# A change to a kernel

A Trainium2 kernel in Tile for eight cores. Each change is traced through the code before it is run; then its result is given, and at the end why.

## The inputs

From the reference program:

~~~python
kernel_name = 'mk_adj_resnorm_d2_adj_64_ac3c1c'
~~~

The reference program's inputs, by name, type and shape, before any split over the cores:

~~~text
x: bfloat16 [4096, 64]
adj: bfloat16 [4096, 4096]
L0_gnn_W1: bfloat16 [64, 64]
L0_gnn_wih1: bfloat16 [192, 64]
L0_gnn_whh1: bfloat16 [192, 64]
L0_gnn_bih1: bfloat16 [192]
L0_gnn_bhh1: bfloat16 [192]
L0_gnn_W2: bfloat16 [64, 64]
L0_gnn_wih2: bfloat16 [192, 64]
L0_gnn_whh2: bfloat16 [192, 64]
L0_gnn_bih2: bfloat16 [192]
L0_gnn_bhh2: bfloat16 [192]
L1_gnn_weight: bfloat16 [64, 64]
L1_gnn_bias: bfloat16 [64]
~~~

## The kernel

This version passes the check below.

~~~python
from concourse import mybir
import concourse.bass as bass
BF = mybir.dt.bfloat16
F32 = mybir.dt.float32
I16 = mybir.dt.int16
ALU = mybir.AluOpType
ACTF = mybir.ActivationFunctionType
GROUP = [list(range(8))]
W_SHIFT = float(2 ** 27)
EPS = 1e-5
def input_shard_spec():
    return {"adj": (("core_a", "core_b", "hbm"), None)}
def kernel(tc, ins, outs):
    nc = tc.nc
    ET = mybir.EngineType
    adj, x, out = ins["adj"], ins["x"], outs[0]
    with tc.sbuf_pool(name="cst", bufs=1) as cst, \
         tc.sbuf_pool(name="big", bufs=1) as big, \
         tc.sbuf_pool(name="wrk", bufs=2) as wrk, \
         tc.psum_pool(name="psw", bufs=3) as psw, \
         tc.psum_pool(name="psg", bufs=2) as psg, \
         tc.psum_pool(name="psr", bufs=2) as psr, \
         tc.psum_pool(name="psm", bufs=1) as psm, \
         tc.manual_schedule(engines={ET.PE, ET.DVE, ET.Activation, ET.Pool, ET.SP}):
        halves = [slice(0, 64), slice(64, 128)]
        qs = [slice(0, 128), slice(128, 256)]
        adjT = [big.tile([128, 4, 512], BF, name=f"adjT{g}") for g in range(8)]
        wT = [big.tile([128, 4, 512], I16, name=f"wT{g}") for g in range(8)]
        xn = {}
        xown = cst.tile([128, 4, 64], BF, name="xown")
        ident = cst.tile([128, 128], BF, name="ident")
        mw = cst.tile([128, 128], BF, name="mw")
        nw = cst.tile([128, 512], BF, name="nw")
        ones1 = cst.tile([1, 256], BF, name="ones1")
        epst = cst.tile([128, 1], F32, name="epst")
        nident = cst.tile([128, 128], BF, name="nident")
        cmat = cst.tile([64, 64], BF, name="cmat")
        bih = [cst.tile([1, 3, 64], BF, name=f"bih{l}") for l in range(2)]
        bhh = [cst.tile([1, 3, 64], BF, name=f"bhh{l}") for l in range(2)]
        brow = [cst.tile([1, 4, 2, 64], BF, name=f"brow{l}") for l in range(2)]
        wg = cst.tile([64, 64], BF, name="wg")
        obias = cst.tile([1, 64], BF, name="obias")
        wl = [cst.tile([64, 64], BF, name=f"Wn{l}") for l in range(2)]
        wih_n = [cst.tile([64, 3, 64], BF, name=f"wihn{l}") for l in range(2)]
        whh_n = [cst.tile([64, 3, 64], BF, name=f"whhn{l}") for l in range(2)]
        fih = [cst.tile([128, 3, 128], BF, name=f"fih{l}") for l in range(2)]
        whh = [cst.tile([128, 3, 128], BF, name=f"whh{l}") for l in range(2)]
        ry = cst.tile([128, 2, 128], BF, name="ry")
        xT = cst.tile([128, 256], BF, name="xT")
        h1T = cst.tile([128, 256], BF, name="h1T")
        hall = [big.tile([128, 8, 2, 64], BF, name=f"hall{q}") for q in range(2)]
        sall = [big.tile([128, 8, 2, 64], BF, name=f"sall{q}") for q in range(2)]
        gat = [big.tile([128, 8, 64], BF, name=f"gat{b}") for b in range(4)]
        def load_x(g):
            xn[g] = wrk.tile([128, 4, 64], BF, name="xn", bufs=3)
            nc.gpsimd.dma_start(out=xn[g][:], in_=x[512 * g:512 * g + 512, :].rearrange("(c p) f -> p c f", p=128))
        def g0(name, l):
            return ins[f"L0_gnn_{name}{l + 1}"]
        def load_bias(e, t, name, l):
            e.dma_start(out=t[l][:], in_=g0(name, l)[:].rearrange("(o k g) -> o k g", o=1, k=3))
        def load_adj(e, g):
            e.dma_start_transpose(out=adjT[g][:], in_=adj[:, 512 * g:512 * (g + 1)])
        def load_w(e, t, name, l):
            e.dma_start(out=t[l][:], in_=g0(name, l)[:, :].rearrange("(k g) d -> g k d", k=3))
        def w_gnn(e, l):
            e.dma_start(out=wl[l][:], in_=g0("W", l)[:, :])
            load_w(e, wih_n, "wih", l)
            load_w(e, whh_n, "whh", l)
        nc.scalar.preload_act_table(ACTF.Tanh)
        load_adj(nc.sync, 7)
        load_adj(nc.sync, 6)
        load_adj(nc.sync, 5)
        w_gnn(nc.scalar, 0)
        load_bias(nc.scalar, bih, "bih", 0)
        load_bias(nc.scalar, bhh, "bhh", 0)
        for g in (4, 3, 2, 1, 0):
            load_adj(nc.sync, g)
        load_x(7)
        nc.vector.memset(mw[:], -128.0)
        nc.vector.memset(ident[:], 0.0)
        nc.vector.memset(nw[:], -128.0)
        nc.vector.memset(ones1[:], 1.0)
        nc.vector.memset(epst[:], EPS)
        for t in (*fih, *whh, ry):
            nc.vector.memset(t[:], 0.0)
        nc.gpsimd.affine_select(out=mw[:], in_=mw[:], compare_op=ALU.is_gt, fill=0.0, base=0,
                                pattern=[[-1, 128]], channel_multiplier=1)
        nc.gpsimd.affine_select(out=mw[:], in_=mw[:], compare_op=ALU.not_equal, fill=12800.0, base=0,
                                pattern=[[-1, 128]], channel_multiplier=1)
        load_x(6)
        nc.gpsimd.affine_select(out=ident[:], in_=ident[:], compare_op=ALU.not_equal, fill=1.0, base=0,
                                pattern=[[-1, 128]], channel_multiplier=1)
        pid = nc.gpsimd.partition_id()
        nc.gpsimd.dma_start(out=xown[:], in_=x[bass.ds(pid * 512, 512), :].rearrange("(b p) f -> p b f", p=128))
        load_x(5)
        nc.gpsimd.tensor_scalar(nident[:], ident[:], -1.0, None, op0=ALU.mult)
        nc.gpsimd.tensor_scalar(cmat[:], ident[0:64, 0:64], -1.0 / 64, None, op0=ALU.add)
        def scale_whh(l):
            nc.gpsimd.tensor_scalar(whh_n[l][:, 2, :], whh_n[l][:, 2, :], 0.5, None, op0=ALU.mult)
        def load_late(g):
            if g >= 3:
                load_x(g - 3)
            if g == 7:
                nc.gpsimd.dma_start(out=wl[1][:], in_=g0("W", 1)[:, :])
            if g == 6:
                load_w(nc.gpsimd, wih_n, "wih", 1)
            if g == 5:
                load_w(nc.gpsimd, whh_n, "whh", 1)
                load_bias(nc.gpsimd, bih, "bih", 1)
            if g == 4:
                load_bias(nc.gpsimd, bhh, "bhh", 1)
                nc.gpsimd.dma_start(out=wg[:], in_=ins["L1_gnn_weight"][:, :])
            if g == 3:
                nc.gpsimd.dma_start(out=obias[:], in_=ins["L1_gnn_bias"][:].rearrange("(o g) -> o g", o=1))
                scale_whh(1)
                prep_bias(1)
                for s in halves:
                    nc.gpsimd.tensor_copy(ry[s, 1, s], cmat[:])
        def prep_bias(l):
            def dup(k0, k1):
                return brow[l][:, k0:k1, :, :]
            def two(ap):
                return ap.unsqueeze(2).to_broadcast([1, ap.shape[1], 2, 64])
            nc.gpsimd.tensor_tensor(dup(0, 2), two(bih[l][:, 0:2, :]), two(bhh[l][:, 0:2, :]), op=ALU.add)
            nc.gpsimd.tensor_scalar(dup(3, 4), two(bhh[l][:, 2:3, :]), 0.5, None, op0=ALU.mult)
            nc.gpsimd.tensor_tensor(dup(2, 3), two(bih[l][:, 2:3, :]), dup(3, 4), op=ALU.add)
        def prep_layer(l):
            wt_ps = psr.tile([64, 4, 64], BF, name="wt_ps", tag="r")
            nc.tensor.transpose(wt_ps[:, 0, :], wl[l][:], ident[0:64, 0:64])
            for k in range(3):
                nc.tensor.transpose(wt_ps[:, 1 + k, :], wih_n[l][:, k, :], ident[0:64, 0:64])
            wt = wrk.tile([64, 4, 64], BF, name="wt")
            nc.scalar.copy(wt[:], wt_ps[:])
            h_ps = psr.tile([128, 3, 64], BF, name="h_ps", tag="r")
            for s in halves:
                for k in range(3):
                    nc.tensor.transpose(h_ps[s, k, :], whh_n[l][:, k, :], ident[0:64, 0:64])
            for s in halves:
                nc.scalar.copy(whh[l][s, :, s], h_ps[s, :, :])
            yield
            f_ps = psr.tile([128, 3, 64], F32, name="f_ps", tag="r")
            for s in halves:
                nc.tensor.matmul(f_ps[s, :, :], wt[:, 0, :], wt[:, 1:4, :], start=True, stop=True)
            for s in halves:
                nc.scalar.copy(fih[l][s, :, s], f_ps[s, :, :])
            yield
        def prep_x():
            x_ps = psr.tile([128, 2, 128], BF, name="x_ps", tag="r")
            for b in range(4):
                nc.tensor.transpose(x_ps[halves[b // 2], b % 2, :], xown[:, b, :], ident[:])
            nc.scalar.copy(xT[:], x_ps[:].rearrange("p q i -> p (q i)"))
            yield
        def prep_ry():
            cw_ps = psr.tile([128, 64], F32, name="cw_ps", tag="r")
            for s in halves:
                nc.tensor.matmul(cw_ps[s, :], cmat[:], wg[:], start=True, stop=True)
            for s in halves:
                nc.scalar.activation(ry[s, 0, s], cw_ps[s, :], ACTF.Copy, scale=W_SHIFT)
            yield
        mask, runs = {}, {31: None}
        def w_mask(g):
            mask[g] = wrk.tile([128, 4, 512], BF, name="mask", bufs=3)
            nc.vector.tensor_scalar(mask[g][:], adjT[g][:], 0.0, None, op0=ALU.not_equal)
        def w_runs(hi, lo):
            for c in range(hi, lo - 1, -1):
                m = mask[c // 4][:, c % 4, :]
                if c == 31:
                    runs[30] = m
                elif c > 0:
                    r = wrk.tile([128, 512], BF, name="run", bufs=10)
                    for q in range(2):
                        nc.vector.tensor_tensor(r[:, 256 * q:256 * q + 256], runs[c][:, 256 * q:256 * q + 256], m[:, 256 * q:256 * q + 256], op=ALU.add)
                    runs[c - 1] = r[:]
        w_todo = list(range(31, -1, -1))
        w_open = []
        def w_mm(n, pool=None, tag="w"):
            for _ in range(n):
                c = w_todo.pop(0)
                pw = (pool or psw).tile([128, 512], F32, name="pw", tag=tag)
                nc.tensor.matmul(pw[:], mw[:], mask[c // 4][:, c % 4, :], start=True, stop=(runs[c] is None))
                if runs[c] is not None:
                    nc.tensor.matmul(pw[:], nw[:, 0:128], runs[c], start=False, stop=True)
                w_open.append((c, pw))
        def w_ev(engines):
            for e in engines:
                c, pw = w_open.pop(0)
                dst = wT[c // 4][:, c % 4, :]
                if e == "A":
                    nc.scalar.activation(dst, pw[:], ACTF.Relu)
                else:
                    nc.vector.tensor_scalar(dst, pw[:], 0.0, None, op0=ALU.max)
        def fill(n):
            for _ in range(n):
                w_mm(1)
                w_ev("A")
        def step(mp, lhs, c, first):
            for h in range(2):
                nc.tensor.matmul(mp[halves[h], :], lhs, adjT[c // 4][:, c % 4, 256 * h:256 * h + 256], start=first, stop=False,
                                 skip_group_check=True)
        def step_q(mp, lhs, c, q, last):
            for h in range(2):
                o = 256 * h + 128 * q
                nc.tensor.matmul(mp[halves[h], qs[q]], lhs, adjT[c // 4][:, c % 4, o:o + 128], start=False, stop=last,
                                 skip_group_check=True)
        hn, gp = [None, None], [None, None]
        def gates_u(l, uT):
            hn_ps = psr.tile([128, 256], F32, name="hn_ps", tag="r")
            nc.tensor.matmul(hn_ps[:], whh[l][:, 2, :], uT[:], start=True, stop=False)
            nc.tensor.matmul(hn_ps[:], brow[l][:, 3, :, :].rearrange("o a b -> o (a b)"), ones1[:], start=False, stop=True)
            hn[l] = cst.tile([128, 256], BF, name=f"hn{l}")
            nc.scalar.copy(hn[l][:], hn_ps[:])
            yield
            gp[l] = []
            for q in range(2):
                t = psg.tile([128, 3, 128], F32, name="gp", tag="g")
                for k in range(3):
                    nc.tensor.matmul(t[:, k, :], whh[l][:, k, :], uT[:, qs[q]], start=(k == 0), stop=False, skip_group_check=True)
                for k in range(3):
                    nc.tensor.matmul(t[:, k, :], brow[l][:, k, :, :].rearrange("o a b -> o (a b)"), ones1[:, 0:128], start=False, stop=False,
                                     skip_group_check=True)
                gp[l].append(t)
                yield
        def gru(l, mp, uT, hook):
            st = [{}, {}]
            g, hs = gp[l], hn[l]
            def tile(q, name):
                st[q][name] = t = wrk.tile([128, 128], BF, name=f"{name}{q}")
                return t[:]
            def act(q, k):
                nc.scalar.activation(tile(q, "rzn"[k]), g[q][:, k, :], ACTF.Tanh, scale=0.5 if k < 2 else 1.0)
            def th(q):
                nc.vector.tensor_tensor(tile(q, "th"), st[q]["r"][:], hs[:, qs[q]], op=ALU.mult)
                nc.tensor.matmul(g[q][:, 2, :], ident[:], st[q]["th"][:], start=False, stop=True, skip_group_check=True)
            def zpart(q):
                nza, z = tile(q, "nza"), st[q]["z"][:]
                nc.vector.tensor_scalar(nza, z, -0.5, -0.5, op0=ALU.mult, op1=ALU.add)
                nc.vector.tensor_scalar(tile(q, "zb"), z, -0.5, 0.5, op0=ALU.mult, op1=ALU.add)
                nc.vector.tensor_tensor(nza, nza, uT[:, qs[q]], op=ALU.mult)
                if l == 1:
                    nc.vector.tensor_tensor(tile(q, "xz"), xT[:, qs[q]], nza, op=ALU.subtract)
            def npart(q):
                v = tile(q, "v")
                nc.vector.tensor_tensor(v, st[q]["n"][:], st[q]["zb"][:], op=ALU.mult)
                if l == 1:
                    nc.vector.tensor_tensor(v, v, st[q]["nza"][:], op=ALU.max)
                rows = psr.tile([128, 128 if l == 0 else 256], F32, name="rows", tag="r")
                first, mat0, mat1 = ("nza", nident[:], ident[:]) if l == 0 else ("xz", ryf, ryf)
                nc.tensor.matmul(rows[:], st[q][first][:], mat0, start=True, stop=False)
                nc.tensor.matmul(rows[:], v, mat1, start=False, stop=True)
                st[q]["rows"] = rows
            for q in range(2):
                nc.vector.tensor_copy(tile(q, "a"), mp[:, qs[q]])
            for q in range(2):
                for k in range(3):
                    nc.tensor.matmul(g[q][:, k, :], fih[l][:, k, :], st[q]["a"][:], start=False, stop=(k < 2), skip_group_check=True)
            hook(0)
            act(0, 0)
            act(0, 1)
            th(0)
            act(1, 0)
            zpart(0)
            act(1, 1)
            th(1)
            act(0, 2)
            act(1, 2)
            if l == 1:
                nc.scalar.preload_act_table(ACTF.Sqrt)
            npart(0)
            hook(1)
            zpart(1)
            npart(1)
            hook(2)
            return st
        ryf = ry[:].rearrange("p a b -> p (a b)")
        mp1 = psm.tile([128, 256], F32, name="mp", tag="mp")
        warm = psr.tile([128, 512], F32, name="warm", tag="r")
        for _ in range(7):
            nc.tensor.matmul(warm[:], nw[:, 0:128], nw[:], start=True, stop=True)
        scale_whh(0)
        prep_bias(0)
        stages = []
        w_load = {7: 3, 6: 3, 5: 3, 4: 3, 3: 3, 2: 3, 1: 2, 0: 0}
        def stage(n=1):
            for _ in range(n):
                while stages and next(stages[0], "end") == "end":
                    stages.pop(0)
        for g in range(7, -1, -1):
            w_mask(g)
            if g > 0:
                for c in range(4 * g + 3, 4 * g - 1, -1):
                    step(mp1, xn[g][:, c % 4, :], c, c == 31)
                w_runs(4 * g + 3, 4 * g)
            else:
                for q in range(2):
                    for c in range(3, -1, -1):
                        step_q(mp1, xn[g][:, c % 4, :], c, q, c == 0)
            load_late(g)
            if g == 7:
                stages += [prep_layer(0)]
            if g == 5:
                stages += [prep_x(), gates_u(0, xT)]
            if g == 2:
                stages += [prep_layer(1), prep_ry()]
            for _ in range(w_load[g]):
                fill(1)
                stage()
        fin = [wrk.tile([128, 64], BF, name=f"fin{b}") for b in range(4)]
        with tc.collective(replica_groups=GROUP, shared_outs=[t[:] for t in (*hall, *sall, *gat)], sems=8) as cc:
            def send(dst, src, i, pat):
                inc = cc.remote_dma_broadcast_einops(dst[:], src[:], remote_sem=cc.sems[i], repeat=pat)
                cc.wait_inc(cc.sems[i], inc, acquire=[dst[:]])
            st = gru(0, mp1, xT, lambda i: w_mm(1))
            for q in range(2):
                snd = wrk.tile([128, 2, 64], BF, name=f"send1{q}")
                nc.scalar.activation(snd[:].rearrange("p h f -> p (h f)"), st[q]["rows"][:], ACTF.Relu)
                send(hall[q], snd, q, "R p h f -> S p R h f")
            for q in range(2):
                nc.vector.tensor_tensor(h1T[:, qs[q]], st[q]["v"][:], st[q]["nza"][:], op=ALU.subtract)
            nc.vector.tensor_scalar(h1T[:], h1T[:], 0.0, None, op0=ALU.max)
            w_ev("AAD")
            while stages:
                stage()
            stages += [gates_u(1, h1T)]
            w_runs(3, 1)
            for _ in range(3):
                fill(1)
                stage()
            stage(2)
            mp2 = psm.tile([128, 256], F32, name="mp", tag="mp")
            for r in range(8):
                for h in range(2):
                    step(mp2, hall[0][:, r, h, :], 4 * r + 2 * h, r + h == 0)
            for q in range(2):
                for r in range(8):
                    for h in range(2):
                        step_q(mp2, hall[1][:, r, h, :], 4 * r + 2 * h + 1, q, r + h == 8)
            x1 = [wrk.tile([128, 2, 64], BF, name=f"x1{q}") for q in range(2)]
            st = gru(1, mp2, h1T, lambda i: w_mm(1))
            w_mm(2, psg, "g")
            for q in range(2):
                yr = st[q]["rows"][:].rearrange("p (a h f) -> p a h f", a=2, h=2)
                bs = wrk.tile([128, 2, 6], F32, name="bs2")
                mv = wrk.tile([128, 2, 2], F32, name="mv2")
                for h in range(2):
                    nc.vector.bn_stats(bs[:, h, :], yr[:, 1, h, :])
                for h in range(2):
                    nc.vector.bn_aggr(mv[:, h, :], bs[:, h, :])
                rs = wrk.tile([128, 2], F32, name="rs")
                nc.scalar.activation(rs[:], mv[:, :, 1], ACTF.Sqrt, bias=epst[:])
                nc.vector.reciprocal(rs[:], rs[:])
                rsb = rs[:].unsqueeze(2).to_broadcast([128, 2, 64])
                snd = wrk.tile([128, 2, 64], BF, name=f"send2{q}")
                nc.vector.tensor_tensor(snd[:], yr[:, 0, :, :], rsb, op=ALU.mult)
                send(sall[q], snd, 2 + q, "R p h f -> S p R h f")
                nc.vector.tensor_tensor(x1[q][:], yr[:, 1, :, :], rsb, op=ALU.mult)
                w_ev("AA")
            fill(len(w_todo))
            w_ev("DA"[:len(w_open)])
            assert not w_open and not w_todo
            po = [psw.tile([128, 64], F32, name="po", tag="w") for b in range(3)] + [psm.tile([128, 64], F32, name="po", tag="mp")]
            for b in range(4):
                nc.tensor.matmul(po[b][:], ones1[:, 0:128], obias[:], start=True, stop=False)
            def l3(b, q):
                for r in range(8):
                    for h in range(2):
                        nc.tensor.matmul(po[b][:], wT[r][:, 2 * h + q, 128 * b:128 * b + 128].bitcast(BF), sall[q][:, r, h, :],
                                         start=False, stop=(q == 1 and r + h == 8))
            for b in range(4):
                l3(b, 0)
            for b in range(4):
                nc.tensor.matmul(po[b][:], ident[:], x1[b % 2][:, b // 2, :], start=False, stop=False)
            for b in range(4):
                l3(b, 1)
                bs = wrk.tile([128, 6], F32, name="bs")
                nc.vector.bn_stats(bs[:], po[b][:])
                mv = wrk.tile([128, 2], F32, name="mv")
                nc.vector.bn_aggr(mv[:], bs[:])
                rs1 = wrk.tile([128, 1], F32, name="rs1")
                nc.scalar.activation(rs1[:], mv[:, 1:2], ACTF.Sqrt, bias=epst[:])
                nc.vector.reciprocal(rs1[:], rs1[:])
                nc.vector.tensor_scalar(fin[b][:], po[b][:], mv[:, 0:1], rs1[:], op0=ALU.subtract, op1=ALU.mult)
                send(gat[b], fin[b], 4 + b, "R p f -> S p R f")
        ov = out[:, :].rearrange("(r b p) f -> b p r f", r=8, b=4)
        for b in range(4):
            (nc.sync if b % 2 == 0 else nc.scalar).dma_start(out=ov[b], in_=gat[b][:])
~~~

## The check

Each version is built for the chip and then run in the instruction-level simulator with its race detector on. The run must end, and the outputs must be finite and agree with the reference within bounds. A version can fail by a data race, a semaphore race, a deadlock, NaN or inf, wrong values, a read of memory that it has not written, or a refusal by the build. The simulator fills memory that was never written with NaN and refuses most reads of bytes that still belong to an earlier tile. Tile gives a tile its slot at its first write; tiles of one tag take their slots in the order in which the code first writes them, while other ready work may be reordered; a deadlock over slots is found when the kernel is built.

## Change 1, to the kernel above

~~~diff
--- before.py
+++ after.py
@@ -31,13 +31,17 @@
         ident = cst.tile([128, 128], BF, name="ident")
         mw = cst.tile([128, 128], BF, name="mw")
         nw = cst.tile([128, 512], BF, name="nw")
-        ones1 = cst.tile([1, 256], BF, name="ones1")
+        pat = cst.tile([3, 3, 256], BF, name="pat")
+        bsc = cst.tile([3, 1], F32, name="bsc")
+        mhalf = cst.tile([128, 2], F32, name="mhalf")
+        ones1 = cst.tile([1, 128], BF, name="ones1")
         epst = cst.tile([128, 1], F32, name="epst")
         nident = cst.tile([128, 128], BF, name="nident")
         cmat = cst.tile([64, 64], BF, name="cmat")
-        bih = [cst.tile([1, 3, 64], BF, name=f"bih{l}") for l in range(2)]
-        bhh = [cst.tile([1, 3, 64], BF, name=f"bhh{l}") for l in range(2)]
-        brow = [cst.tile([1, 4, 2, 64], BF, name=f"brow{l}") for l in range(2)]
+        bih = [cst.tile([3, 64], BF, name=f"bih{l}") for l in range(2)]
+        bhh = [cst.tile([3, 64], BF, name=f"bhh{l}") for l in range(2)]
+        bhs = [cst.tile([3, 2, 64], BF, name=f"bhs{l}") for l in range(2)]
+        brow = [cst.tile([3, 2, 64], BF, name=f"brow{l}") for l in range(2)]
         wg = cst.tile([64, 64], BF, name="wg")
         obias = cst.tile([1, 64], BF, name="obias")
         wl = [cst.tile([64, 64], BF, name=f"Wn{l}") for l in range(2)]
@@ -57,7 +61,7 @@
         def g0(name, l):
             return ins[f"L0_gnn_{name}{l + 1}"]
         def load_bias(e, t, name, l):
-            e.dma_start(out=t[l][:], in_=g0(name, l)[:].rearrange("(o k g) -> o k g", o=1, k=3))
+            e.dma_start(out=t[l][:], in_=g0(name, l)[:].rearrange("(k g) -> k g", k=3))
         def load_adj(e, g):
             e.dma_start_transpose(out=adjT[g][:], in_=adj[:, 512 * g:512 * (g + 1)])
         def load_w(e, t, name, l):
@@ -80,6 +84,9 @@
         nc.vector.memset(ident[:], 0.0)
         nc.vector.memset(nw[:], -128.0)
         nc.vector.memset(ones1[:], 1.0)
+        nc.vector.memset(mhalf[:], -0.5)
+        nc.vector.memset(pat[:], 1.0)
+        nc.vector.memset(bsc[:], 1.0)
         nc.vector.memset(epst[:], EPS)
         for t in (*fih, *whh, ry):
             nc.vector.memset(t[:], 0.0)
@@ -93,10 +100,14 @@
         pid = nc.gpsimd.partition_id()
         nc.gpsimd.dma_start(out=xown[:], in_=x[bass.ds(pid * 512, 512), :].rearrange("(b p) f -> p b f", p=128))
         load_x(5)
+        nc.gpsimd.affine_select(out=pat[:], in_=pat[:], compare_op=ALU.is_equal, fill=0.0, base=0,
+                                pattern=[[-1, 3], [0, 256]], channel_multiplier=1)
+        nc.gpsimd.affine_select(out=bsc[:], in_=bsc[:], compare_op=ALU.not_equal, fill=0.5, base=-2,
+                                pattern=[[0, 1]], channel_multiplier=1)
         nc.gpsimd.tensor_scalar(nident[:], ident[:], -1.0, None, op0=ALU.mult)
         nc.gpsimd.tensor_scalar(cmat[:], ident[0:64, 0:64], -1.0 / 64, None, op0=ALU.add)
         def scale_whh(l):
-            nc.gpsimd.tensor_scalar(whh_n[l][:, 2, :], whh_n[l][:, 2, :], 0.5, None, op0=ALU.mult)
+            nc.vector.tensor_scalar(whh_n[l][:, 2, :], whh_n[l][:, 2, :], 0.5, None, op0=ALU.mult)
         def load_late(g):
             if g >= 3:
                 load_x(g - 3)
@@ -112,18 +123,13 @@
                 nc.gpsimd.dma_start(out=wg[:], in_=ins["L1_gnn_weight"][:, :])
             if g == 3:
                 nc.gpsimd.dma_start(out=obias[:], in_=ins["L1_gnn_bias"][:].rearrange("(o g) -> o g", o=1))
-                scale_whh(1)
                 prep_bias(1)
                 for s in halves:
                     nc.gpsimd.tensor_copy(ry[s, 1, s], cmat[:])
         def prep_bias(l):
-            def dup(k0, k1):
-                return brow[l][:, k0:k1, :, :]
-            def two(ap):
-                return ap.unsqueeze(2).to_broadcast([1, ap.shape[1], 2, 64])
-            nc.gpsimd.tensor_tensor(dup(0, 2), two(bih[l][:, 0:2, :]), two(bhh[l][:, 0:2, :]), op=ALU.add)
-            nc.gpsimd.tensor_scalar(dup(3, 4), two(bhh[l][:, 2:3, :]), 0.5, None, op0=ALU.mult)
-            nc.gpsimd.tensor_tensor(dup(2, 3), two(bih[l][:, 2:3, :]), dup(3, 4), op=ALU.add)
+            two = bhh[l][:].unsqueeze(1).to_broadcast([3, 2, 64])
+            nc.gpsimd.tensor_scalar(bhs[l][:], two, bsc[:], None, op0=ALU.mult)
+            nc.gpsimd.tensor_tensor(brow[l][:], bih[l][:].unsqueeze(1).to_broadcast([3, 2, 64]), bhs[l][:], op=ALU.add)
         def prep_layer(l):
             wt_ps = psr.tile([64, 4, 64], BF, name="wt_ps", tag="r")
             nc.tensor.transpose(wt_ps[:, 0, :], wl[l][:], ident[0:64, 0:64])
@@ -206,7 +212,7 @@
         def gates_u(l, uT):
             hn_ps = psr.tile([128, 256], F32, name="hn_ps", tag="r")
             nc.tensor.matmul(hn_ps[:], whh[l][:, 2, :], uT[:], start=True, stop=False)
-            nc.tensor.matmul(hn_ps[:], brow[l][:, 3, :, :].rearrange("o a b -> o (a b)"), ones1[:], start=False, stop=True)
+            nc.tensor.matmul(hn_ps[:], bhs[l][:].rearrange("k a b -> k (a b)"), pat[:, 2, :], start=False, stop=True)
             hn[l] = cst.tile([128, 256], BF, name=f"hn{l}")
             nc.scalar.copy(hn[l][:], hn_ps[:])
             yield
@@ -215,9 +221,8 @@
                 t = psg.tile([128, 3, 128], F32, name="gp", tag="g")
                 for k in range(3):
                     nc.tensor.matmul(t[:, k, :], whh[l][:, k, :], uT[:, qs[q]], start=(k == 0), stop=False, skip_group_check=True)
-                for k in range(3):
-                    nc.tensor.matmul(t[:, k, :], brow[l][:, k, :, :].rearrange("o a b -> o (a b)"), ones1[:, 0:128], start=False, stop=False,
-                                     skip_group_check=True)
+                nc.tensor.matmul(t[:], brow[l][:].rearrange("k a b -> k (a b)"), pat[:, :, 0:128], start=False, stop=False,
+                                 skip_group_check=True)
                 gp[l].append(t)
                 yield
         def gru(l, mp, uT, hook):
@@ -263,8 +268,6 @@
             th(1)
             act(0, 2)
             act(1, 2)
-            if l == 1:
-                nc.scalar.preload_act_table(ACTF.Sqrt)
             npart(0)
             hook(1)
             zpart(1)
@@ -276,16 +279,19 @@
         warm = psr.tile([128, 512], F32, name="warm", tag="r")
         for _ in range(7):
             nc.tensor.matmul(warm[:], nw[:, 0:128], nw[:], start=True, stop=True)
-        scale_whh(0)
         prep_bias(0)
         stages = []
-        w_load = {7: 3, 6: 3, 5: 3, 4: 3, 3: 3, 2: 3, 1: 2, 0: 0}
+        w_load = {7: 4, 6: 4, 5: 3, 4: 2, 3: 2, 2: 2, 1: 0, 0: 0}
         def stage(n=1):
             for _ in range(n):
                 while stages and next(stages[0], "end") == "end":
                     stages.pop(0)
         for g in range(7, -1, -1):
             w_mask(g)
+            if g == 7:
+                scale_whh(0)
+            if g == 1:
+                scale_whh(1)
             if g > 0:
                 for c in range(4 * g + 3, 4 * g - 1, -1):
                     step(mp1, xn[g][:, c % 4, :], c, c == 31)
@@ -298,9 +304,9 @@
             if g == 7:
                 stages += [prep_layer(0)]
             if g == 5:
-                stages += [prep_x(), gates_u(0, xT)]
-            if g == 2:
-                stages += [prep_layer(1), prep_ry()]
+                stages += [prep_x()]
+            if g == 4:
+                stages += [gates_u(0, xT)]
             for _ in range(w_load[g]):
                 fill(1)
                 stage()
@@ -318,11 +324,10 @@
                 nc.vector.tensor_tensor(h1T[:, qs[q]], st[q]["v"][:], st[q]["nza"][:], op=ALU.subtract)
             nc.vector.tensor_scalar(h1T[:], h1T[:], 0.0, None, op0=ALU.max)
             w_ev("AAD")
-            while stages:
-                stage()
-            stages += [gates_u(1, h1T)]
+            stages += [prep_layer(1), prep_ry(), gates_u(1, h1T)]
             w_runs(3, 1)
-            for _ in range(3):
+            stage(3)
+            for _ in range(2):
                 fill(1)
                 stage()
             stage(2)
@@ -336,6 +341,7 @@
                         step_q(mp2, hall[1][:, r, h, :], 4 * r + 2 * h + 1, q, r + h == 8)
             x1 = [wrk.tile([128, 2, 64], BF, name=f"x1{q}") for q in range(2)]
             st = gru(1, mp2, h1T, lambda i: w_mm(1))
+            w_ev("AA")
             w_mm(2, psg, "g")
             for q in range(2):
                 yr = st[q]["rows"][:].rearrange("p (a h f) -> p a h f", a=2, h=2)
@@ -346,40 +352,49 @@
                 for h in range(2):
                     nc.vector.bn_aggr(mv[:, h, :], bs[:, h, :])
                 rs = wrk.tile([128, 2], F32, name="rs")
-                nc.scalar.activation(rs[:], mv[:, :, 1], ACTF.Sqrt, bias=epst[:])
-                nc.vector.reciprocal(rs[:], rs[:])
+                nc.vector.tensor_scalar(rs[:], mv[:, :, 1], EPS, None, op0=ALU.add)
+                nc.gpsimd.tensor_tensor(rs[:], rs[:], mhalf[:], op=ALU.pow)
                 rsb = rs[:].unsqueeze(2).to_broadcast([128, 2, 64])
                 snd = wrk.tile([128, 2, 64], BF, name=f"send2{q}")
                 nc.vector.tensor_tensor(snd[:], yr[:, 0, :, :], rsb, op=ALU.mult)
                 send(sall[q], snd, 2 + q, "R p h f -> S p R h f")
                 nc.vector.tensor_tensor(x1[q][:], yr[:, 1, :, :], rsb, op=ALU.mult)
-                w_ev("AA")
-            fill(len(w_todo))
-            w_ev("DA"[:len(w_open)])
-            assert not w_open and not w_todo
-            po = [psw.tile([128, 64], F32, name="po", tag="w") for b in range(3)] + [psm.tile([128, 64], F32, name="po", tag="mp")]
+                w_ev("AA" if q == 0 else "A")
+                w_mm(2 if q == 0 else 3)
+            w_ev("DAADA"[:len(w_open)])
+            nc.scalar.preload_act_table(ACTF.Sqrt)
+            assert not w_open and not w_todo, (w_open, w_todo)
+            po = [psg.tile([128, 64], F32, name="po", tag="g") for b in range(2)] + [psm.tile([128, 64], F32, name="po", tag="mp")]
+            po += [psw.tile([128, 64], F32, name="po", tag="w")]
             for b in range(4):
-                nc.tensor.matmul(po[b][:], ones1[:, 0:128], obias[:], start=True, stop=False)
+                nc.tensor.matmul(po[b][:], ones1[:], obias[:], start=True, stop=False)
             def l3(b, q):
-                for r in range(8):
+                for r in range(7, -1, -1):
                     for h in range(2):
                         nc.tensor.matmul(po[b][:], wT[r][:, 2 * h + q, 128 * b:128 * b + 128].bitcast(BF), sall[q][:, r, h, :],
-                                         start=False, stop=(q == 1 and r + h == 8))
+                                         start=False, stop=(q == 1 and r == 0 and h == 1))
             for b in range(4):
                 l3(b, 0)
             for b in range(4):
                 nc.tensor.matmul(po[b][:], ident[:], x1[b % 2][:, b // 2, :], start=False, stop=False)
+            fs = []
+            def finish(b):
+                mv, rs1 = fs[b]
+                nc.vector.reciprocal(rs1[:], rs1[:])
+                nc.vector.tensor_scalar(fin[b][:], po[b][:], mv[:, 0:1], rs1[:], op0=ALU.subtract, op1=ALU.mult)
+                send(gat[b], fin[b], 4 + b, "R p f -> S p R f")
             for b in range(4):
                 l3(b, 1)
                 bs = wrk.tile([128, 6], F32, name="bs")
                 nc.vector.bn_stats(bs[:], po[b][:])
-                mv = wrk.tile([128, 2], F32, name="mv")
+                mv = wrk.tile([128, 2], F32, name=f"mv{b}")
                 nc.vector.bn_aggr(mv[:], bs[:])
-                rs1 = wrk.tile([128, 1], F32, name="rs1")
+                rs1 = wrk.tile([128, 1], F32, name=f"rs1{b}")
                 nc.scalar.activation(rs1[:], mv[:, 1:2], ACTF.Sqrt, bias=epst[:])
-                nc.vector.reciprocal(rs1[:], rs1[:])
-                nc.vector.tensor_scalar(fin[b][:], po[b][:], mv[:, 0:1], rs1[:], op0=ALU.subtract, op1=ALU.mult)
-                send(gat[b], fin[b], 4 + b, "R p f -> S p R f")
+                fs.append((mv, rs1))
+                if b > 0:
+                    finish(b - 1)
+            finish(3)
         ov = out[:, :].rearrange("(r b p) f -> b p r f", r=8, b=4)
         for b in range(4):
             (nc.sync if b % 2 == 0 else nc.scalar).dma_start(out=ov[b], in_=gat[b][:])
~~~

### Trace

1. The diff, in order.
- New `pat` [3,3,256], `bsc` [3,1], `mhalf` [128,2] and `bhs`; `ones1` shrinks to [1,128]; `bih`, `bhh`, `brow` move to three partitions.
- `load_bias` writes [3,64].
- Three DVE memsets and two Pool `affine_select`s are added; `scale_whh` moves to DVE.
- `prep_bias` becomes two Pool operations; `gates_u` takes its biases by K=3 matmuls.
- The Sqrt preload moves; `w_load` changes; the `scale_whh` calls move to g=7 and g=1.
- `prep_layer(1)` and `prep_ry` move after `gru(0)`.
- The layer-2 rstd uses Pool `pow`; the `w_ev`/`w_mm` split after `gru(1)` changes.
- `po` pools change, `l3` reverses r, and `finish` lags one block.
- `mask` (bufs=3), `run` (bufs=10) and `psw` (bufs=3) keep their sizes.

2. Bias values. The pattern in `pat` evaluates p - k and keeps 1.0 where it is zero, so row p is one only in block k=p. `bsc` evaluates p - 2, so only row 2 becomes 0.5. `bhs` is then (bhh_r, bhh_z, 0.5 bhh_n), and `brow` is (sum, sum, bih_n + 0.5 bhh_n). `pat[:, 2, :]` picks row 2 for `hn_ps`, and `pat[:, :, 0:128]` gives 384 columns matching `t[:]`, 1536 bytes in one bank. Both operands have three partitions from 0. The values equal the old ones.

3. Are the new tiles written before being read? `pat`, `bsc` and `mhalf` are memset before the Pool selects; `prep_bias(0)` follows these in text. `ones1[:]` is read at 128 columns, its full width. `whh_n[0]` is loaded on the ACT queue and scaled at g=7 before `prep_layer(0)` joins `stages`; `whh_n[1]` is loaded at g=5 and scaled at g=1. All are tracked tiles, so this closes.

4. Pool `pow`: `rs` and `mhalf` are both SBUF, as the Trainium skill's PSUM page requires of GpSimd operands. (var+eps)^-0.5 is the same quantity. `rs` goes DVE, Pool, DVE through tracked accesses.

5. Count of w blocks. The loop fills 4+4+3+2+2+2 = 17, so c = 31..15. `gru(0)` hooks take 14, 13, 12; two fills take 11, 10; `gru(1)` hooks take 9, 8, 7; psg takes 6, 5; q=0 takes 4, 3; q=1 takes 2, 1, 0. The total is 32. `w_open` runs 3, 1, 3, 1, 3, 2, 5 and then `"DAADA"` clears it. The assert holds.

6. psw at the end: 9, 8, 7 hold three slots; 4, 3, 2 reuse them; 1 needs 4 evicted and 0 needs 3 evicted. Those evictions come later in the text, on DVE and ACT, and need only matmuls 4 and 3, which PE issues earlier. Nothing on DVE or ACT ahead of them needs blocks 1 or 0, so there is no cycle.

7. Does the smaller `w_load` still free `mask` slots in time? Three slots: masks 7, 6, 5; then 4 takes 7's, 3 takes 6's, 2 takes 5's, 1 takes 4's, 0 takes 3's. At `w_mask(1)` mask 4 must be finished: its last block c=16 is filled at g=2, so this trip closes. At `w_mask(0)` mask 3 must be finished, that is c = 15, 14, 13, 12. Only 15 is filled in the loop. In the old code 3·6+2 = 20 fills reached c=12 at g=1, before `w_mask(0)`.

8. The `run` ring, ten slots: `runs[k]` is allocation 29-k. At g=1 `w_runs(7, 4)` writes `runs[6]` to `runs[3]`, allocations 23 to 26, which displace allocations 13 to 16: `runs[16]`, `runs[15]`, `runs[14]`, `runs[13]`. Blocks 16 and 15 are filled at g=2. `runs[14]` is read by `w_mm` for c=14, now in `hook(0)` of `gru(0)`, and `runs[13]` by c=13, in `hook(1)`. In the old code c=14 was filled at g=2 and c=13 by the fill just after this `w_runs`, whose PE and ACT work needed nothing later from DVE.

9. Is there a cycle? DVE reaches the write of `runs[4]` at g=1 and needs PE to finish block 14. On PE that block stands in `hook(0)`, after `nc.tensor.matmul(g[q][:, k, :], fih[l][:, k, :], st[q]["a"][:], ...)`. The tile `a` is written by `nc.vector.tensor_copy(tile(q, "a"), mp[:, qs[q]])`, which stands on DVE after `w_runs(7, 4)` and `w_mask(0)`. So DVE waits on PE, and PE on a later DVE instruction. `w_mask(0)` closes a second cycle: block 12 is in `hook(2)`, after the `rows` matmuls that need DVE's `v`.

10. Could DVE run the copies of `a` ahead of the blocked write? They do not need `mask[0]` or `runs[4]`, so free reordering would escape both cycles. The kernel opens `tc.manual_schedule(engines={ET.PE, ET.DVE, ...})` over all five engines, and its hand-placed hooks make sense only if each engine keeps the written order. The Trainium skill describes the VectorE queue as strict FIFO, so once issued in that order nothing overtakes. The builder's exact treatment of this context is not printed; that is the remaining doubt.

11. Remaining places. After `gru(0)`, `stage(3)` runs both `prep_layer(1)` parts and `prep_ry`; two more give `hn` and the first gate tile; `stage(2)` gives the second and ends. The `l3` stop is r=0, h=1, the last trip. `mv{b}` and `rs1{b}` have distinct tags, and the lagged `finish` reads live data. `po` takes two psg slots, one psm and one psw after their evictions. These hold.

12. Weighing: arithmetic, counts and tile lifetimes hold. The one fault is the slot cycle, first at `runs[4]` and again at `mask[0]`, certain if each engine keeps its written order. The forecast is a deadlock over slots found at build.

Verdict before the run: it deadlocks (chance of passing: 23 in 100).

### Result

The version deadlocked.

~~~text
concourse.bass_interp.DeadlockException: Deadlock detected!
Tile run_512 (needed by I-513, InstTensorTensor from kernel.py::178) is waiting for a slot of tag 'run' (without tag= or offset=, a tile's tag is its name) of pool 'wrk' (bufs=10); all of that tag's slots are held by run_433, run_436, run_439, run_442, run_475, run_478, run_481, run_484, run_506, run_509.
If the tiles on a line above must be live at the same time, raise bufs= for their tag or give some of them another tag.
Core 0, ins I-514, InstTensorTensor from kernel.py::178 deadlocked waiting for instruction I-513, InstTensorTensor from kernel.py::178 to start in instruction I-514
Core 0, ins I-516, InstTensorTensor from kernel.py::178 deadlocked waiting for instruction I-513, InstTensorTensor from kernel.py::178 to complete in instruction I-516
Core 0, ins I-519, InstTensorScalarPtr from kernel.py::169 deadlocked waiting for instruction I-517, InstTensorTensor from kernel.py::178 to start in instruction I-519
Core 0, ins I-544, InstTensorCopy from kernel.py::257 deadlocked waiting for instruction I-519, InstTensorScalarPtr from kernel.py::169 to start in instruction I-544
Core 0, ins I-546, InstTensorCopy from kernel.py::257 deadlocked waiting for instruction I-544, InstTensorCopy from kernel.py::257 to start in instruction I-546
Core 0, ins I-547, InstMatmult from kernel.py::260 deadlock
~~~

## Trying a fix

Steps 7 to 9 found this. Needed `run_512` is `runs[4]`; the ten holders, `run_433` to `run_509`, are `runs[14]` to `runs[5]`. After 17 fills, `runs[14]` to `runs[3]` need twelve slots. `mask[0]` hides behind it: masks 3, 2, 1, 0 need four. Deeper rings keep the new `w_load`.

~~~diff
--- before.py
+++ after.py
@@ -166,5 +166,5 @@
         mask, runs = {}, {31: None}
         def w_mask(g):
-            mask[g] = wrk.tile([128, 4, 512], BF, name="mask", bufs=3)
+            mask[g] = wrk.tile([128, 4, 512], BF, name="mask", bufs=4)
             nc.vector.tensor_scalar(mask[g][:], adjT[g][:], 0.0, None, op0=ALU.not_equal)
         def w_runs(hi, lo):
@@ -174,5 +174,5 @@
                     runs[30] = m
                 elif c > 0:
-                    r = wrk.tile([128, 512], BF, name="run", bufs=10)
+                    r = wrk.tile([128, 512], BF, name="run", bufs=12)
                     for q in range(2):
                         nc.vector.tensor_tensor(r[:, 256 * q:256 * q + 256], runs[c][:, 256 * q:256 * q + 256], m[:, 256 * q:256 * q + 256], op=ALU.add)
~~~

With twelve slots `w_runs(7, 4)` finishes, and with four masks `w_mask(0)` starts without block 12. After `gru(0)`, blocks 14 to 12 are issued, so `runs[11]` to `runs[0]` again fit exactly in twelve. The patch adds 6 KiB per partition: 2 for `run`, 4 for `mask`, well inside SBUF. The later psg and psr reuses follow earlier reads, and the psw reuses stand as in step 6. What remains is an unseen fault in the Pool `pow` or the tail. Chance of passing: 87 in 100.

The patched version passed the check.

The run confirms that twelve `run` slots and four `mask` slots together pass the check; it was not run on a chip. The patch cures the fault, adds no order and keeps the new `w_load`. It gives up 6 KiB per partition. Neither hunk was run alone, so the need for the `mask` hunk rests on the count, and by that count neither ring has a slot to spare.

## Why change 1 failed

A ring needs a slot for each tile whose last reader stands behind work that the writing engine does only after the blocked write. That rule follows from Tile's slot reuse and the engine order that the message shows on DVE. The old `w_load` protected both rings: it put block 14 at g=2 and blocks 13 and 12 at g=1, ahead of `gru(0)`.

On a chip. The build stops while the instructions are being ordered, so no program exists and nothing reaches a chip.

The trace in hindsight. Steps 7, 8 and 9 decided it, and their counts hold: 17 fills, allocation 25 displacing 15, and an old total of 20 with c=12 last.

Step 10 left open whether DVE could run the copies of `a` early. The message settles it for DVE: the copies wait, through the write of `mask[0]`, for I-517, an add at the line of `w_runs`. The wait of I-517 itself is not printed, but by the code it is the second half of `runs[3]`, which reads the blocked `runs[4]`. The printed lines break off at the first PE instruction, so that block 14 stands behind the copies on PE rests on the code. Step 9's second cycle, through `mask[0]`, was not run on its own; the patched version lacks it, since a fourth slot lets `mask[0]` start while `mask[3]` is still held.

Step 11 calls the tags of `mv{b}` distinct. They are so among themselves, but `mv2` is also the name of the layer-2 tile; its readers are done by then, so the reuse is harmless.

To carry over. When a change moves consumers of a ring of tiles later, number the ring's allocations, find which tile each new one displaces, and check that no use of the displaced tile is, or waits for, work that the writing engine does only after that write.
